# A change to a kernel

A Trainium2 kernel in Tile for eight cores. Each change is traced through the code before it is run; then its result is given, and at the end why.

## The inputs

From the reference program:

~~~python
kernel_name = 'mk_seq_preln_d1_jaxref_r8_ceedd5'
_drawn_inputs = setup_float32
def setup_float32(seed: int=0):
    np.random.seed(seed)
    _w = jnp.asarray
    def _L0_attn_setup():
        import jax, jax.numpy as jnp
        import numpy as np
        DIM = 128
        HEADS = 16
        HEAD_DIM = 64
        WINDOW = 64
        key = jax.random.key(0)
        ks = jax.random.split(key, 9)
        s = lambda fan_in: 1.0 / np.sqrt(fan_in)
        x = jax.random.normal(ks[0], (2, 256, DIM), dtype=jnp.float32)
        W1 = jax.random.uniform(ks[1], (DIM, DIM), jnp.float32, -s(DIM), s(DIM))
        b1 = jax.random.uniform(ks[2], (DIM,), jnp.float32, -s(DIM), s(DIM))
        W2 = jax.random.uniform(ks[3], (DIM, DIM), jnp.float32, -s(DIM), s(DIM))
        b2 = jax.random.uniform(ks[4], (DIM,), jnp.float32, -s(DIM), s(DIM))
        Wg = jax.random.uniform(ks[5], (3 * HEADS * HEAD_DIM, DIM), jnp.float32, -s(DIM), s(DIM))
        bg = jax.random.uniform(ks[6], (3 * HEADS * HEAD_DIM,), jnp.float32, -s(DIM), s(DIM))
        Wo = jax.random.uniform(ks[7], (DIM, HEADS * HEAD_DIM), jnp.float32, -s(HEADS * HEAD_DIM), s(HEADS * HEAD_DIM))
        bo = jax.random.uniform(ks[8], (DIM,), jnp.float32, -s(HEADS * HEAD_DIM), s(HEADS * HEAD_DIM))
        return {'x': x, 'W1': W1, 'b1': b1, 'W2': W2, 'b2': b2, 'Wg': Wg, 'bg': bg, 'Wo': Wo, 'bo': bo}
    _L0_attn_in = _L0_attn_setup()
    def _L0_ffn_setup():
        import jax, jax.numpy as jnp
        import numpy as np
        N_EMBD = 128
        N_STATE = 512
        key = jax.random.key(0)
        k_x, k_w1, k_b1, k_w2, k_b2 = jax.random.split(key, 5)
        x = jax.random.normal(k_x, (4, 256, N_EMBD), dtype=jnp.float32)
        w1 = jax.random.normal(k_w1, (N_EMBD, N_STATE), dtype=jnp.float32) * (1.0 / np.sqrt(N_EMBD))
        b1 = jax.random.normal(k_b1, (N_STATE,), dtype=jnp.float32) * 0.02
        w2 = jax.random.normal(k_w2, (N_STATE, N_EMBD), dtype=jnp.float32) * (1.0 / np.sqrt(N_STATE))
        b2 = jax.random.normal(k_b2, (N_EMBD,), dtype=jnp.float32) * 0.02
        return {'x': x, 'w1': w1, 'b1': b1, 'w2': w2, 'b2': b2}
    _L0_ffn_in = _L0_ffn_setup()
    _d = {'L0_attn_x': _L0_attn_in['x'], 'L0_attn_W1': _L0_attn_in['W1'], 'L0_attn_b1': _L0_attn_in['b1'], 'L0_attn_W2': _L0_attn_in['W2'], 'L0_attn_b2': _L0_attn_in['b2'], 'L0_attn_Wg': _L0_attn_in['Wg'], 'L0_attn_bg': _L0_attn_in['bg'], 'L0_attn_Wo': _L0_attn_in['Wo'], 'L0_attn_bo': _L0_attn_in['bo'], 'L0_ffn_w1': _L0_ffn_in['w1'], 'L0_ffn_b1': _L0_ffn_in['b1'], 'L0_ffn_w2': _L0_ffn_in['w2'], 'L0_ffn_b2': _L0_ffn_in['b2']}
    _x0 = _d['L0_attn_x']
    _d['L0_attn_x'] = jax.random.normal(jax.random.fold_in(jax.random.key(0), 1), (32, 256, 128), dtype=_x0.dtype)
    del _x0
    return _d
def setup_float32(seed=0):
    import zlib
    import numpy as np
    out = dict(_drawn_inputs(seed))
    spreads = {}
    factors = {'L0_attn_W1': 8.0,
     'L0_attn_b1': 8.0,
     'L0_attn_W2': 3.973,
     'L0_attn_b2': 2.733,
     'L0_attn_bo': 8.197,
     'L0_ffn_b1': 5.085,
     'L0_ffn_b2': 3.33}
    for name, (base, spread) in spreads.items():
        noise = np.random.default_rng([zlib.crc32(name.encode()), seed]).standard_normal(out[name].shape)
        drawn = base * np.exp(spread * noise) if base else spread * noise
        out[name] = jnp.asarray(drawn.astype(out[name].dtype))
    for name, factor in factors.items():
        out[name] = (out[name] * factor).astype(out[name].dtype)
    return out
def setup_inputs():
    return {k: jnp.asarray(v).astype(jnp.bfloat16) for k, v in setup_float32(0).items()}
~~~

## The kernel

This version passes the check below.

~~~python
import numpy as np
import ml_dtypes
from concourse import bass, mybir
from concourse.kernels.custom_comms.mesh import tile_mesh_allgather_device
F32 = mybir.dt.float32
BF = mybir.dt.bfloat16
AX = mybir.AxisListType
ALU = mybir.AluOpType
ACT = mybir.ActivationFunctionType
NB = 4
NH = 60
NEG = -1e30
GROUPS = [list(range(8))]
def input_shard_spec():
    return {"L0_attn_x": (("core_a", "core_b", "hbm"), None, None)}
def _const_tables():
    bf = ml_dtypes.bfloat16
    cq = np.zeros((128, 2, 128), np.float32)
    for i in range(192):
        r = i if i < 60 else i - 60 if i < 64 else i - 64 if i < 124 else i - 124 if i < 184 else i - 184
        cq[i % 128, i // 128, r] = 1.0
        cq[i % 128, i // 128, 64 + r] = 1.0
    aug = np.zeros((128, 6, 128), np.float32)
    j = np.arange(128)
    for g in range(2):
        for k, off in ((0, 64), (1, 124), (3, 0), (4, 60), (5, 120)):
            for r in range(NH):
                aug[64 * g + r, k, :] = np.where(j >= off + r, NEG, 0.0)
    msk = np.zeros((128, 3, 128), np.float32)
    for g in range(2):
        for r in range(64):
            msk[64 * g + r, 0, r] = 1.0
            msk[64 * g + r, 1, 64 + r] = 1.0
            msk[64 * g + r, 2, :64] = np.where(np.arange(64) >= r, NEG, 0.0)
            msk[64 * g + r, 2, 64:] = NEG
    sel = np.zeros((128, 4), np.float32)
    for g in range(2):
        for i in range(4):
            sel[64 * g + NH + i, i] = 1.0
    ident = np.eye(128, dtype=np.float32)
    return [np.ascontiguousarray(a.reshape(128, -1)).astype(bf) for a in (cq, aug, msk, ident, sel)]
def kernel(tc, ins, outs):
    nc = tc.nc
    out = outs[0]
    x = ins["L0_attn_x"]
    cq_np, aug_np, msk_np, id_np, sel_np = _const_tables()
    cq_d = nc.inline_tensor(cq_np, "c_cq")
    aug_d = nc.inline_tensor(aug_np, "c_aug")
    msk_d = nc.inline_tensor(msk_np, "c_msk")
    sel_d = nc.inline_tensor(sel_np, "c_sel")
    id_d = nc.inline_tensor(id_np, "c_id")
    with (
        tc.sbuf_pool(name="const", bufs=1) as cp,
        tc.sbuf_pool(name="work", bufs=2) as wp,
        tc.psum_pool(name="ss", bufs=2) as ssp,
        tc.psum_pool(name="mm", bufs=4) as mp,
    ):
        xs = cp.tile([128, 8, 128], BF, name="xs")
        ident = cp.tile([128, 128], BF, name="ident")
        w1n = cp.tile([128, 2, 128], BF, name="w1n")
        wgn = cp.tile([128, 3, 8, 128], BF, name="wgn")
        won = cp.tile([128, 1024], BF, name="won")
        f1 = cp.tile([128, 512], BF, name="f1")
        f2 = cp.tile([128, 4, 128], BF, name="f2")
        augb = cp.tile([128, 6, 128], BF, name="augb")
        aug = cp.tile([128, 4, 6, 128], BF, name="aug")
        sel = cp.tile([128, 4], BF, name="sel")
        self_ = cp.tile([128, 4], F32, name="self_")
        msk = cp.tile([128, 3, 128], BF, name="msk")
        cqs = [cp.tile([128, 2, 128], BF, name=f"cq{i}") for i in range(2)]
        b1 = cp.tile([128, 1], BF, name="b1")
        b2 = cp.tile([128, 1], BF, name="b2")
        bgn = cp.tile([24, 128], BF, name="bgn")
        bqs = cp.tile([128, 8], F32, name="bqs")
        bv = cp.tile([128, 8], BF, name="bv")
        fb1 = cp.tile([128, 4], BF, name="fb1")
        bo_b = cp.tile([128, 128], BF, name="bo_b")
        fb2_b = cp.tile([128, 128], BF, name="fb2_b")
        warm = cp.tile([128, 1], F32, name="warm")
        xsb = xs[:].rearrange("p (b n) d -> p b n d", n=2)
        xf = x[:, :, :].rearrange("b (p n) d -> p b n d", n=2)
        wgf = ins["L0_attn_Wg"][:, :].rearrange("(s p n) d -> p s n d", s=3, n=8)
        nc.sync.dma_start(out=xsb[:, 0], in_=xf[:, 0])
        nc.scalar.dma_start(out=ident[:], in_=id_d[:, :])
        nc.gpsimd.dma_start(out=b1[:], in_=ins["L0_attn_b1"][:].unsqueeze(1))
        nc.sync.dma_start(out=w1n[:, 0], in_=ins["L0_attn_W1"][:, :])
        nc.scalar.dma_start(out=w1n[:, 1], in_=ins["L0_attn_W2"][:, :])
        nc.sync.dma_start(out=wgn[:, 0], in_=wgf[:, 0])
        nc.scalar.dma_start(out=wgn[:, 1], in_=wgf[:, 1])
        nc.gpsimd.dma_start(out=b2[:], in_=ins["L0_attn_b2"][:].unsqueeze(1))
        nc.gpsimd.dma_start(out=bgn[:], in_=ins["L0_attn_bg"][:].rearrange("(n p) -> n p", p=128))
        nc.sync.dma_start(out=msk[:].rearrange("p a b -> p (a b)"), in_=msk_d[:, :])
        nc.sync.dma_start(out=wgn[:, 2], in_=wgf[:, 2])
        nc.sync.dma_start(out=cqs[0][:].rearrange("p a b -> p (a b)"), in_=cq_d[:, :])
        nc.sync.dma_start(out=sel[:], in_=sel_d[:, :])
        nc.sync.dma_start(out=augb[:].rearrange("p a b -> p (a b)"), in_=aug_d[:, :])
        nc.sync.dma_start(out=xsb[:, 1:4], in_=xf[:, 1:4])
        nc.sync.dma_start(out=won[:], in_=ins["L0_attn_Wo"][:, :])
        nc.gpsimd.dma_start(out=bo_b[:], in_=ins["L0_attn_bo"][:].partition_broadcast(128))
        nc.sync.dma_start(out=f1[:], in_=ins["L0_ffn_w1"][:, :])
        nc.sync.dma_start(out=f2[:], in_=ins["L0_ffn_w2"][:, :].rearrange("(p n) d -> p n d", n=4))
        nc.gpsimd.dma_start(out=fb1[:], in_=ins["L0_ffn_b1"][:].rearrange("(p n) -> p n", n=4))
        nc.gpsimd.dma_start(out=fb2_b[:], in_=ins["L0_ffn_b2"][:].partition_broadcast(128))
        nc.gpsimd.memset(warm[:], 0.0)
        nc.scalar.activation(warm[:], warm[:], ACT.Tanh)
        mhalf = cp.tile([128, 8], F32, name="mhalf")
        nc.gpsimd.memset(mhalf[:], -0.5)
        b1h = cp.tile([128, 1], F32, name="b1h")
        nc.gpsimd.tensor_scalar(b1h[:], b1[:], 0.5, None, op0=ALU.mult)
        bgp = cp.tile([24, 2, 8, 8], BF, name="bgp")
        nc.gpsimd.tensor_copy(bgp[:], bgn[:].rearrange("t (g c n) -> t g n c", g=2, n=8))
        wonp = cp.tile([128, 8, 2, 8, 8], BF, name="wonp")
        w12t = cp.tile([128, 2, 128], BF, name="w12t")
        wgt = cp.tile([128, 3, 16, 8, 8], BF, name="wgt")
        wot = cp.tile([128, 8, 128], BF, name="wot")
        ht = [cp.tile([128, 256], BF, name=f"ht{b}") for b in range(NB)]
        vbuf = [cp.tile([128, 2, 8, 65], BF, name=f"v{i}") for i in range(3)]
        pbuf = [cp.tile([128, 2, 512], BF, name=f"pb{i}") for i in range(4)]
        for v in vbuf:
            nc.gpsimd.memset(v[:, :, :, 64:65], 1.0)
        for p in pbuf:
            nc.gpsimd.memset(p[:, :, 0:64], 0.0)
        xb = cp.tile([128, 8, 128], F32, name="xb")
        outt = cp.tile([128, 8, 128], BF, name="outt")
        every = cp.tile([128, 8, 1024], BF, name="every")
        wq = lambda t: wgt[:, 0, 2 * t : 2 * t + 2].rearrange("p a b c -> p (a b c)")
        wk = lambda t: wgt[:, 1, 2 * t : 2 * t + 2].rearrange("p a b c -> p (a b c)")
        def copy(eng, dst, src):
            if eng is nc.scalar:
                nc.scalar.copy(dst, src)
            else:
                eng.tensor_copy(dst, src)
        def mtile(shape, dt, name):
            return mp.tile(shape, dt, name=name, tag="mm")
        def wg_section(s, eng):
            ps = mtile([128, 8, 128], BF, "wps")
            for n in range(8):
                nc.tensor.transpose(ps[:, n], wgn[:, s, n], ident[:])
            for hh, e in enumerate(eng):
                copy(e, wgt[:, s, 8 * hh : 8 * hh + 8], ps[:, :, 64 * hh : 64 * hh + 64].rearrange("p n (h c) -> p h n c", c=8))
        def rstd_of(mv, n, nm):
            r = wp.tile([128, n], F32, name=nm)
            nc.gpsimd.tensor_scalar(r[:], mv[:, :, 1], 1e-5, None, op0=ALU.add)
            nc.gpsimd.tensor_tensor(r[:], r[:], mhalf[:, 0:n], op=ALU.pow)
            return r
        def ln(src, nm, eng):
            st = wp.tile([128, 2, 6], F32, name="st" + nm)
            mv = wp.tile([128, 2, 2], F32, name="mv" + nm)
            for n in range(2):
                nc.vector.bn_stats(st[:, n], src[:, n])
                nc.vector.bn_aggr(mv[:, n], st[:, n])
            r = rstd_of(mv, 2, "rs" + nm)
            xn = wp.tile([128, 2, 128], BF, name="xn" + nm)
            for n in range(2):
                eng.tensor_scalar(xn[:, n], src[:, n], mv[:, n, 0:1], r[:, n : n + 1], op0=ALU.subtract, op1=ALU.mult)
            return xn
        def front(b):
            xn = ln(xs[:, 2 * b : 2 * b + 2], "1", nc.vector if b == 0 else nc.gpsimd)
            yield
            xt = wp.tile([128, 256], BF, name="xt")
            ps = mtile([128, 2, 128], BF, "tps")
            for n in range(2):
                nc.tensor.transpose(ps[:, n], xn[:, n], ident[:])
            nc.scalar.copy(xt[:].rearrange("d (p n) -> d n p", n=2), ps[:])
            yield
            z = mtile([128, 256], F32, "z")
            nc.tensor.matmul(z[:], lhsT=w12t[:, 0], rhs=xt[:], start=True, stop=True)
            th = wp.tile([128, 256], F32, name="th")
            zb = wp.tile([128, 256], F32, name="zb")
            nc.scalar.activation(th[:], z[:], ACT.Tanh, bias=b1h[:, 0:1], scale=0.5)
            if b == 0:
                nc.vector.tensor_scalar(zb[:], z[:], b1[:, 0:1], None, op0=ALU.add)
            else:
                nc.scalar.activation(zb[:], z[:], ACT.Identity, bias=b1[:, 0:1])
            uu = wp.tile([128, 256], BF, name="uu")
            if b == 0:
                nc.vector.scalar_tensor_tensor(uu[:], th[:], 1.0, zb[:], op0=ALU.add, op1=ALU.mult)
            else:
                nc.gpsimd.tensor_scalar(th[:], th[:], 1.0, None, op0=ALU.add)
                nc.gpsimd.tensor_tensor(uu[:], th[:], zb[:], op=ALU.mult)
            yield
            hp = mtile([128, 256], F32, "hp")
            nc.tensor.matmul(hp[:], lhsT=w12t[:, 1], rhs=uu[:], start=True, stop=True)
            nc.scalar.activation(ht[b][:], hp[:], ACT.Identity, bias=b2[:, 0:1], scale=0.5)
        qk = {}
        def proj(u, part):
            b, half = divmod(u, 2)
            if part == 0:
                qk[u] = (wp.tile([128, 4, 256], BF, name="qt", bufs=4), wp.tile([128, 4, 256], BF, name="kt", bufs=4))
            qt, kt = qk[u]
            kind, i = (("q", 0), ("k", 0), ("v", 0), ("q", 1), ("k", 1), ("v", 1))[part]
            if kind == "q":
                ps = mtile([128, 2, 256], F32, "qp")
                for n in range(2):
                    nc.tensor.matmul(ps[:, n], lhsT=wq(4 * half + 2 * i + n), rhs=ht[b][:], start=n == 0, stop=True, skip_group_check=True)
                for n in range(2):
                    t = 4 * half + 2 * i + n
                    nc.scalar.activation(qt[:, 2 * i + n], ps[:, n], ACT.Identity, bias=bqs[:, t : t + 1], scale=0.125)
            elif kind == "k":
                ps = mtile([128, 2, 256], F32, "kp")
                for n in range(2):
                    nc.tensor.matmul(ps[:, n], lhsT=wk(4 * half + 2 * i + n), rhs=ht[b][:], start=n == 0, stop=True, skip_group_check=True)
                nc.scalar.copy(kt[:, 2 * i : 2 * i + 2], ps[:])
            else:
                ps = mtile([128, 8, 64], F32, "vp")
                nc.tensor.matmul(
                    ps[:].rearrange("p a b -> p (a b)"),
                    lhsT=ht[b][:, 128 * i : 128 * i + 128],
                    rhs=wgt[:, 2, 8 * half : 8 * half + 8].rearrange("p a b c -> p (a b c)"),
                    start=True,
                    stop=True,
                )
                nc.scalar.copy(vbuf[u % 3][:, i, :, 0:64], ps[:])
        gs = [slice(64 * g, 64 * g + 64) for g in range(2)]
        def smax(k):
            u, i = divmod(k, 4)
            qt, kt = qk[u]
            s = ssp.tile([128, 2, 512], F32, name="s", tag="ss")
            mm = lambda g, o, l, r, st: nc.tensor.matmul(s[:, g, o], lhsT=l, rhs=r, start=st, stop=True, skip_group_check=True)
            for g in range(2):
                mm(g, slice(0, 192), qt[gs[g], i, 0:128], kt[gs[g], i, 0:192], True)
            for g in range(2):
                mm(g, slice(192, 448), qt[gs[g], i, 128:256], kt[gs[g], i, :], False)
            for g in range(2):
                mm(g, slice(64, 192), msk[gs[g], 0], msk[gs[g], 2], False)
            for g in range(2):
                mm(g, slice(384, 448), msk[gs[g], 0], msk[gs[g], 2, 0:64], False)
            for g in range(2):
                mm(g, slice(128, 192), msk[gs[g], 1], msk[gs[g], 2, 0:64], False)
            cq = cqs[u % 2]
            for qb, (lo, hi) in enumerate(((0, 192), (192, 448))):
                nc.vector.tensor_reduce(
                    cq[:, qb].rearrange("p (g c) -> p g c", g=2)[:, :, NH + i],
                    s[:, :, lo:hi],
                    axis=AX.X,
                    op=ALU.max,
                    negate=True,
                )
        zt = {}
        def zbuild(u):
            z = wp.tile([128, 256], BF, name="zt")
            ps = mtile([128, 2, 128], BF, "zps")
            for qb in range(2):
                nc.tensor.transpose(ps[:, qb], cqs[u % 2][:, qb], ident[:])
            nc.scalar.copy(z[:], ps[:].rearrange("p a b -> p (a b)"))
            zt[u] = z
        ACOLS = ((64, 124, 3, -64), (124, 184, 4, -64), (184, 256, 5, -64), (0, 60, 0, 192), (60, 64, 1, 192), (64, 256, 2, 192))
        def scoret(k):
            u, i = divmod(k, 4)
            qt, kt = qk[u]
            z = zt[u]
            s = ssp.tile([128, 2, 512], F32, name="st_", tag="ss")
            mm = lambda g, o, l, r, st: nc.tensor.matmul(s[:, g, o], lhsT=l, rhs=r, start=st, stop=True, skip_group_check=True)
            for g in range(2):
                mm(g, slice(0, 192), kt[gs[g], i, 128:256], qt[gs[g], i, 64:256], True)
            for g in range(2):
                mm(g, slice(192, 448), kt[gs[g], i, 0:128], qt[gs[g], i, :], False)
            for lo, hi, j, sh in ACOLS:
                for g in range(2):
                    mm(g, slice(lo + sh, hi + sh), aug[gs[g], i, j], z[gs[g], lo:hi], False)
            nc.scalar.activation(pbuf[k % 4][:, :, 64:512], s[:, :, 0:448], ACT.Exp)
        ot = {}
        ons = {}
        def pv(k):
            u, i = divmod(k, 4)
            p = pbuf[k % 4]
            o = mtile([128, 4, 65], F32, "o")
            v = vbuf[u % 3]
            for qb in range(2):
                for g in range(2):
                    c = 2 * qb + g
                    h = 2 * i + g
                    nc.tensor.matmul(o[:, c], lhsT=p[:, g, 256 + 128 * qb : 384 + 128 * qb], rhs=v[:, 0, h], start=c == 0, stop=False, skip_group_check=True)
                    nc.tensor.matmul(o[:, c], lhsT=p[:, g, 128 * qb : 128 * qb + 128], rhs=v[:, 1, h], start=False, stop=True, skip_group_check=True)
            rl = wp.tile([128, 4, 1], F32, name="rl")
            nc.vector.reciprocal(rl[:], o[:, :, 64:65])
            on = wp.tile([128, 4, 64], BF, name="on", bufs=3)
            nc.vector.tensor_tensor(on[:], o[:, :, 0:64], rl[:].broadcast_to([128, 4, 64]), op=ALU.mult)
            ons[k] = on
        def otr(k):
            u, i = divmod(k, 4)
            b, half = divmod(u, 2)
            on = ons.pop(k)
            if half == 0 and i == 0:
                ot[b] = wp.tile([128, 8, 256], BF, name="ot", bufs=3)
            ps = mtile([128, 2, 128], BF, "ops")
            for qb in range(2):
                nc.tensor.transpose(ps[:, qb], on[:, 2 * qb : 2 * qb + 2].rearrange("p a b -> p (a b)"), ident[:])
            nc.vector.tensor_copy(ot[b][:, 4 * half + i], ps[:].rearrange("p a b -> p (a b)"))
        mid = {}
        def tail_a(b, early=None):
            y = mtile([128, 2, 128], F32, "y")
            otb = ot[b][:].rearrange("c t (p n) -> c t n p", n=2)
            for t in range(8):
                for n in range(2):
                    nc.tensor.matmul(
                        y[:, n], lhsT=otb[:, t, n], rhs=wot[:, t],
                        start=n == 0 and t == 0, stop=t == 7, skip_group_check=True,
                    )
                if t == 6 and early is not None:
                    early()
            x2 = wp.tile([128, 2, 128], F32, name="x2")
            nc.vector.tensor_tensor(x2[:], y[:], xb[:, 2 * b : 2 * b + 2], op=ALU.add)
            yield
            xn = ln(x2, "2", nc.vector if b == NB - 1 else nc.gpsimd)
            yield
            xt = wp.tile([128, 256], BF, name="xt2", bufs=4)
            ps = mtile([128, 2, 128], BF, "tps2")
            for n in range(2):
                nc.tensor.transpose(ps[:, n], xn[:, n], ident[:])
            copy(nc.vector if b == NB - 1 else nc.scalar, xt[:], ps[:].rearrange("p a b -> p (a b)"))
            x3 = wp.tile([128, 2, 128], F32, name="x3", bufs=4)
            nc.gpsimd.tensor_tensor(x3[:], x2[:], fb2_b[:].unsqueeze(1).broadcast_to([128, 2, 128]), op=ALU.add)
            mid[b] = (xt, x3)
        f1v = f1[:].rearrange("p (c n) -> p n c", n=4)
        def tail_b(b):
            xt, x3 = mid[b]
            gt = wp.tile([128, 4, 256], BF, name="gt")
            for c2 in range(2):
                ps = mtile([128, 2, 256], F32, "fp")
                for n in range(2):
                    nc.tensor.matmul(ps[:, n], lhsT=f1v[:, 2 * c2 + n], rhs=xt[:], start=n == 0, stop=True, skip_group_check=True)
                for n in range(2):
                    c = 2 * c2 + n
                    nc.scalar.activation(gt[:, c], ps[:, n], ACT.Gelu, bias=fb1[:, c : c + 1])
            yo = mtile([128, 2, 128], F32, "yo")
            for n in range(2):
                for c in range(4):
                    nc.tensor.matmul(yo[:, n], lhsT=gt[:, c, 128 * n : 128 * n + 128], rhs=f2[:, c], start=n == 0 and c == 0, stop=c == 3, skip_group_check=True)
            nc.vector.tensor_tensor(outt[:, 2 * b : 2 * b + 2], yo[:], x3[:], op=ALU.add)
        def wo_setup():
            ps = mtile([128, 8, 128], BF, "wops")
            for t in range(8):
                nc.tensor.transpose(ps[:, t], wonp[:, t].rearrange("p g n c -> p (g n c)"), ident[:])
            nc.scalar.copy(wot[:], ps[:])
            yield
            bop = mtile([128, 128], F32, "bop")
            for t in range(8):
                nc.tensor.matmul(bop[:], lhsT=bv[:, t : t + 1].broadcast_to([128, 128]), rhs=wot[:, t], start=t == 0, stop=t == 7)
            bob = cp.tile([128, 128], F32, name="bob")
            nc.vector.tensor_tensor(bob[:], bop[:], bo_b[:], op=ALU.add)
            nc.gpsimd.tensor_tensor(xb[:], xs[:], bob[:].unsqueeze(1).broadcast_to([128, 8, 128]), op=ALU.add)
        def run(gen):
            for _ in gen:
                pass
        ps = mtile([128, 2, 128], BF, "w12ps")
        for n in range(2):
            nc.tensor.transpose(ps[:, n], w1n[:, n], ident[:])
        nc.scalar.copy(w12t[:], ps[:])
        f = front(0)
        next(f)
        wg_section(0, (nc.scalar, nc.vector))
        next(f)
        wg_section(1, (nc.scalar, nc.vector))
        next(f)
        bps = mtile([128, 24], BF, "bps")
        nc.tensor.transpose(bps[:], bgp[:].rearrange("t g n c -> t (g n c)"), ident[0:24, 0:24])
        nc.vector.tensor_scalar(bqs[:], bps[:, 0:8], 0.125, None, op0=ALU.mult)
        nc.vector.tensor_copy(bv[:], bps[:, 16:24])
        run(f)
        nc.gpsimd.tensor_copy(cqs[1][:], cqs[0][:])
        nc.gpsimd.tensor_copy(self_[:], sel[:])
        wonv = won[:].rearrange("p (t g c n) -> p t g n c", t=8, g=2, n=8)
        for i in range(4):
            nc.gpsimd.tensor_scalar(aug[:, i], augb[:], self_[:, i : i + 1], None, op0=ALU.add)
        for t in range(8):
            nc.gpsimd.tensor_copy(wonp[:, t], wonv[:, t])
        proj(0, 0)
        proj(0, 1)
        proj(0, 3)
        proj(0, 4)
        bg = []
        bg.append(front(1))
        NK = 8 * NB
        sched = {}
        for u in range(1, 2 * NB):
            for part, d in ((0, 0), (1, 1), (2, 1), (3, 2), (4, 3), (5, 3)):
                sched.setdefault(4 * u - 9 + d, []).append((u, part))
        ET = mybir.EngineType
        with tc.manual_schedule(engines={ET.PE, ET.Activation, ET.DVE}):
            for k in range(-7, NK):
                if k >= 0:
                    pv(k)
                if k >= 1:
                    otr(k - 1)
                if k % 4 == 1 and (k + 3) // 4 < 2 * NB:
                    zbuild((k + 3) // 4)
                if 0 <= k + 2 < NK:
                    scoret(k + 2)
                if k + 7 < NK:
                    smax(k + 7)
                for u, part in sched.get(k, ()):
                    proj(u, part)
                if k == -6:
                    wg_section(2, (nc.scalar, nc.vector))
                if k == -4:
                    proj(0, 2)
                if k == -3:
                    proj(0, 5)
                    bg.append(wo_setup())
                if k in (-1, 7):
                    bg.append(front((k + 1) // 8 + 2))
                if k >= 8 and k % 8 == 0:
                    bg.append(tail_a(k // 8 - 1))
                if bg:
                    if next(bg[0], 0) == 0:
                        bg.pop(0)
            while bg:
                run(bg.pop(0))
            tl = tail_a(NB - 1, lambda: otr(NK - 1))
            next(tl)
            for b in range(NB - 1):
                tail_b(b)
            run(tl)
            tail_b(NB - 1)
        tile_mesh_allgather_device(
            tc, every[:], outt[:].rearrange("p a b -> p (a b)"), "R p f -> S p R f", replica_groups=GROUPS
        )
        nc.sync.dma_start(
            out=out[:, :, :].rearrange("(r b) (p n) d -> p (r b) (n d)", r=8, n=2),
            in_=every[:].rearrange("p r (b m) -> p (r b) m", m=256),
        )
~~~

## The check

Each version is built for the chip and then run in the instruction-level simulator with its race detector on. The run must end, and the outputs must be finite and agree with the reference within bounds. A version can fail by a data race, a semaphore race, a deadlock, NaN or inf, wrong values, a read of memory that it has not written, or a refusal by the build. The simulator fills memory that was never written with NaN and refuses most reads of bytes that still belong to an earlier tile. Tile gives a tile its slot at its first write; tiles of one tag take their slots in the order in which the code first writes them, while other ready work may be reordered; a deadlock over slots is found when the kernel is built. The race detector takes semaphore waits and drains, with what follows from them, as order. Queue order serves between TensorE's matmuls and transposes, except in the row-tile case below; on another engine it does not order a compute instruction's write after an earlier compute instruction's read, whatever the distance. It also counts as data races, when nothing orders them, two engines on one PSUM bank and 32-partition quadrant, reads included; two matmuls from different row tiles of one tiling mode into one bank and quadrant; and two Pool instructions in which different Q7 cores both read or both write the same 16 partitions, the cores being counted from each operand's start partition. A wait on an engine's compute instruction covers its earlier compute instructions. Most reads of SBUF or PSUM bytes last written under another tensor's name are refused, padding included.

## Change 1, to the kernel above

~~~diff
--- before.py
+++ after.py
@@ -91,7 +91,8 @@
         nc.gpsimd.dma_start(out=bgn[:], in_=ins["L0_attn_bg"][:].rearrange("(n p) -> n p", p=128))
         nc.sync.dma_start(out=msk[:].rearrange("p a b -> p (a b)"), in_=msk_d[:, :])
         nc.sync.dma_start(out=wgn[:, 2], in_=wgf[:, 2])
-        nc.sync.dma_start(out=cqs[0][:].rearrange("p a b -> p (a b)"), in_=cq_d[:, :])
+        for c in cqs:
+            nc.sync.dma_start(out=c[:].rearrange("p a b -> p (a b)"), in_=cq_d[:, :])
         nc.sync.dma_start(out=sel[:], in_=sel_d[:, :])
         nc.sync.dma_start(out=augb[:].rearrange("p a b -> p (a b)"), in_=aug_d[:, :])
         nc.sync.dma_start(out=xsb[:, 1:4], in_=xf[:, 1:4])
@@ -143,25 +144,32 @@
             nc.gpsimd.tensor_scalar(r[:], mv[:, :, 1], 1e-5, None, op0=ALU.add)
             nc.gpsimd.tensor_tensor(r[:], r[:], mhalf[:, 0:n], op=ALU.pow)
             return r
-        def ln(src, nm, eng):
+        def ln_stats(src, nm):
             st = wp.tile([128, 2, 6], F32, name="st" + nm)
             mv = wp.tile([128, 2, 2], F32, name="mv" + nm)
             for n in range(2):
                 nc.vector.bn_stats(st[:, n], src[:, n])
+            for n in range(2):
                 nc.vector.bn_aggr(mv[:, n], st[:, n])
-            r = rstd_of(mv, 2, "rs" + nm)
+            return mv, rstd_of(mv, 2, "rs" + nm)
+        def ln_apply(src, nm, eng, mv, r):
             xn = wp.tile([128, 2, 128], BF, name="xn" + nm)
             for n in range(2):
                 eng.tensor_scalar(xn[:, n], src[:, n], mv[:, n, 0:1], r[:, n : n + 1], op0=ALU.subtract, op1=ALU.mult)
             return xn
         def front(b):
-            xn = ln(xs[:, 2 * b : 2 * b + 2], "1", nc.vector if b == 0 else nc.gpsimd)
+            src = xs[:, 2 * b : 2 * b + 2]
+            mv, r = ln_stats(src, "1")
+            yield
+            xn = ln_apply(src, "1", nc.vector if b == 0 else nc.gpsimd, mv, r)
+            yield
             yield
             xt = wp.tile([128, 256], BF, name="xt")
             ps = mtile([128, 2, 128], BF, "tps")
             for n in range(2):
                 nc.tensor.transpose(ps[:, n], xn[:, n], ident[:])
             nc.scalar.copy(xt[:].rearrange("d (p n) -> d n p", n=2), ps[:])
+            yield
             yield
             z = mtile([128, 256], F32, "z")
             nc.tensor.matmul(z[:], lhsT=w12t[:, 0], rhs=xt[:], start=True, stop=True)
@@ -178,6 +186,7 @@
             else:
                 nc.gpsimd.tensor_scalar(th[:], th[:], 1.0, None, op0=ALU.add)
                 nc.gpsimd.tensor_tensor(uu[:], th[:], zb[:], op=ALU.mult)
+            yield
             yield
             hp = mtile([128, 256], F32, "hp")
             nc.tensor.matmul(hp[:], lhsT=w12t[:, 1], rhs=uu[:], start=True, stop=True)
@@ -274,6 +283,8 @@
                     nc.tensor.matmul(o[:, c], lhsT=p[:, g, 128 * qb : 128 * qb + 128], rhs=v[:, 1, h], start=False, stop=True, skip_group_check=True)
             rl = wp.tile([128, 4, 1], F32, name="rl")
             nc.vector.reciprocal(rl[:], o[:, :, 64:65])
+            if k >= 1:
+                otr(k - 1)
             on = wp.tile([128, 4, 64], BF, name="on", bufs=3)
             nc.vector.tensor_tensor(on[:], o[:, :, 0:64], rl[:].broadcast_to([128, 4, 64]), op=ALU.mult)
             ons[k] = on
@@ -302,7 +313,10 @@
             x2 = wp.tile([128, 2, 128], F32, name="x2")
             nc.vector.tensor_tensor(x2[:], y[:], xb[:, 2 * b : 2 * b + 2], op=ALU.add)
             yield
-            xn = ln(x2, "2", nc.vector if b == NB - 1 else nc.gpsimd)
+            mv, r = ln_stats(x2, "2")
+            yield
+            xn = ln_apply(x2, "2", nc.vector if b == NB - 1 else nc.gpsimd, mv, r)
+            yield
             yield
             xt = wp.tile([128, 256], BF, name="xt2", bufs=4)
             ps = mtile([128, 2, 128], BF, "tps2")
@@ -333,6 +347,7 @@
             for t in range(8):
                 nc.tensor.transpose(ps[:, t], wonp[:, t].rearrange("p g n c -> p (g n c)"), ident[:])
             nc.scalar.copy(wot[:], ps[:])
+            yield
             yield
             bop = mtile([128, 128], F32, "bop")
             for t in range(8):
@@ -348,21 +363,21 @@
             nc.tensor.transpose(ps[:, n], w1n[:, n], ident[:])
         nc.scalar.copy(w12t[:], ps[:])
         f = front(0)
-        next(f)
+        for _ in range(4):
+            next(f)
         wg_section(0, (nc.scalar, nc.vector))
         next(f)
+        next(f)
         wg_section(1, (nc.scalar, nc.vector))
-        next(f)
         bps = mtile([128, 24], BF, "bps")
         nc.tensor.transpose(bps[:], bgp[:].rearrange("t g n c -> t (g n c)"), ident[0:24, 0:24])
         nc.vector.tensor_scalar(bqs[:], bps[:, 0:8], 0.125, None, op0=ALU.mult)
         nc.vector.tensor_copy(bv[:], bps[:, 16:24])
         run(f)
-        nc.gpsimd.tensor_copy(cqs[1][:], cqs[0][:])
         nc.gpsimd.tensor_copy(self_[:], sel[:])
         wonv = won[:].rearrange("p (t g c n) -> p t g n c", t=8, g=2, n=8)
         for i in range(4):
-            nc.gpsimd.tensor_scalar(aug[:, i], augb[:], self_[:, i : i + 1], None, op0=ALU.add)
+            nc.vector.tensor_scalar(aug[:, i], augb[:], self_[:, i : i + 1], None, op0=ALU.add)
         for t in range(8):
             nc.gpsimd.tensor_copy(wonp[:, t], wonv[:, t])
         proj(0, 0)
@@ -370,7 +385,10 @@
         proj(0, 3)
         proj(0, 4)
         bg = []
-        bg.append(front(1))
+        f = front(1)
+        for _ in range(3):
+            next(f)
+        bg.append(f)
         NK = 8 * NB
         sched = {}
         for u in range(1, 2 * NB):
@@ -381,8 +399,6 @@
             for k in range(-7, NK):
                 if k >= 0:
                     pv(k)
-                if k >= 1:
-                    otr(k - 1)
                 if k % 4 == 1 and (k + 3) // 4 < 2 * NB:
                     zbuild((k + 3) // 4)
                 if 0 <= k + 2 < NK:
@@ -398,13 +414,11 @@
                 if k == -3:
                     proj(0, 5)
                     bg.append(wo_setup())
-                if k in (-1, 7):
-                    bg.append(front((k + 1) // 8 + 2))
+                if k in (-3, 5):
+                    bg.append(front((k + 3) // 8 + 2))
                 if k >= 8 and k % 8 == 0:
                     bg.append(tail_a(k // 8 - 1))
-                if bg:
-                    if next(bg[0], 0) == 0:
-                        bg.pop(0)
+                bg = [g for g in bg if next(g, 0) is None]
             while bg:
                 run(bg.pop(0))
             tl = tail_a(NB - 1, lambda: otr(NK - 1))
~~~

### Trace

1. The hunks, in the diff's order.
   - DMA hunk: `cqs[0]` and `cqs[1]` are both loaded from `cq_d` on the sync queue.
   - `ln` is split into `ln_stats` (tags st, mv, rs) and `ln_apply` (tag xn); the two `bn_stats` now precede the two `bn_aggr`.
   - `front` gets four more yields.
   - `pv` calls `otr(k - 1)` between the reciprocal and the multiply (tags mm, on, ot).
   - `tail_a` gets two more yields, `wo_setup` one.
   - Prologue: the `next(f)` counts change, the `cqs[1]` Pool copy goes, and the four `aug` adds move from Pool to VectorE.
   - `front(1)` is advanced three times before the loop.
   - Main loop: the separate `otr` call goes, fronts start at k = -3 and 5, and every generator in `bg` advances each trip.

2. `cqs[1]`: who writes it before its first read? At k=-7, `k % 4 == 1` holds in Python and (k+3)//4 = -1, so `zbuild(-1)` transposes `cqs[1]`. The removed Pool copy used to fill it; `for c in cqs` now fills all 256 columns by DMA, in source order before that read. Tile waits on the DMA's completion, so neither unwritten bytes nor a race appears. The contents equal `cqs[0]`'s table. `smax(4)` at k=-3 then overwrites columns 60 and 124 of each half, tracked against the k=-7 transposes.

3. `ln_stats`: `st[:, n]` is [128,6] and `mv[:, n]` is [128,2] for each n. Each `bn_aggr` still reads its own stats, and `rstd_of` reads both variances afterwards. `ln_apply` gets the same `mv` and `r` as arguments. `src` is an AP slice in `front` and the tile `x2` in `tail_a`; both take `src[:, n]`, as earlier. With two slots per tag, can a held `mv1` be overwritten? `front(1)` finishes its apply before the loop, `front(2)` applies at k=-2, and `front(3)` at k=6; at most one is outstanding.

4. `front(0)` by hand. The yields are: 1 stats, 2 apply, 3 empty, 4 after `xt`, 5 empty, 6 after `uu`, 7 empty, then `hp` and the end. Four nexts reach yield 4; `w12t` was written earlier and `xt` is now issued. After `wg_section(0)`, two nexts pass 5 and run `z`, `th`, `zb`, `uu` to 6. `run(f)` passes 7 and writes `ht[0]`, before `proj(0, 0)`. `bqs` is also written before that projection. The order holds.

5. `front(1)`: three nexts give stats, apply and the empty yield. In the loop k=-7 does `xt`, -6 nothing, -5 `z` and `uu`, -4 nothing, -3 `hp` into `ht[1]`. Its first reader is `proj(2, 0)`, at 4*2-9 = -1. `front(2)`, from (-3+3)//8+2 = 2, does stats at -3, apply at -2, `xt` at 0, `z` at 2, `ht[2]` at 4; its reader is u=4 at k=7. `front(3)` is started at 5 and writes `ht[3]` at 12; its reader is u=6 at k=15. All reads come later in the code than the writes, so each carries a dependency on the right value.

6. `bg = [g for g in bg if next(g, 0) is None]`: a bare yield returns None and is kept; an exhausted generator returns 0 and is dropped. `wo_setup` issues transposes at -3, nothing at -2, and `bop` and `xb` at -1. `xb` is first read by `tail_a(0)` at k=8. `tail_a(0)` does `y` and `x2` at 8, stats at 9, apply at 10, nothing at 11, `mid[0]` at 12; batches 1 and 2 end at 20 and 28. `bg` is empty after k=31, and `mid` has entries 0 to 2 before the `tail_b` calls. `next(tl)` stops after `x2`, and `run(tl)` fills `mid[3]` before its `tail_b`.

7. `otr` inside `pv`. At k=0 it is skipped; at k=1 it pops `ons[0]`; at k=8 it handles head pair 7, so `ot[0]` is complete before `tail_a(0)` in that trip; at k=31 it does 30, and the lambda does 31 before the t=7 matmuls. No pair is missed or doubled.
   Could holding `o` across the `ops` tile close a slot cycle? PE order: matmuls of pv(k), transposes of otr(k-1). DVE order: reciprocal(k), copy of `ops`, multiply(k). The transposes need `on(k-1)`, from the previous trip's multiply, which needs nothing later. `o` and `ops` occupy two of four mm slots, and every earlier mm tile has readers already issued on ACT or DVE. No edge runs backward. `on` has three slots, and at most two are live.

8. Concurrent generators and mm slots. At k=-3 `hp` of `front(1)` and `wops` are taken in one trip. Each mm tile is written and consumed within one generator step; no mm tile is held across a yield. The only cross-engine feed is Pool: `uu` depends on `th` and `zb` two trips earlier, and `xn` on statistics issued earlier. Pool never needs a later PE, ACT or DVE instruction for these, so slot waits drain.
   PSUM: `o` and `ops` are two live tiles and sit in different banks, and the DVE reads are serialized against PE writes within a bank.

9. `aug` on VectorE: input `augb` bf16 SBUF, pointer scalar `self_[:, i : i + 1]` fp32 [128,1], output bf16 SBUF, all starting at partition 0. The Trainium skill says a VectorE scalar operand is a [P,1] value per partition, so it is legal. Each add has one SBUF tensor input, and no VectorE instruction in this kernel has two that start in different quadrants, so the two-input quadrant hang does not apply; a 2-port mode here only blocks Pool for the instruction's length. `self_` comes from a Pool copy and Tile inserts the wait. The arithmetic is still fp32 -1e30 or 0 plus 0 or 1, the same bf16 results. First reader: `scoret(0)` at k=-2, later in code; the write precedes the manual block on DVE.

10. Pool neighbours: removing the `cqs[1]` copy and the adds leaves `self_`, `wonp` and `front(1)`'s `rstd_of` and apply, all starting at partition 0, so their cores match partition for partition. The removed copy's only consumers were readers of `cqs[1]`, now covered by the DMA wait. No SBUF or PSUM tile grew.

11. Weighing: no place yields a fault. The riskiest new access is the `ops` allocation while `o` still awaits its multiply; it is closed by `ons.pop(k)` taking a tile whose multiply was issued in the preceding trip, with four mm slots. The second is `ht[b]` under the slower generators, closed by the k=-3, 4 and 12 writes ahead of k=-1, 7 and 15. The forecast is that the version passes.

Verdict before the run: it passes the check (chance of passing: 90 in 100).

### Result

The version passed the check.

## Why change 1 passed

A near version read memory that it had not written, or went out of bounds:

~~~text
concourse.bass_interp.WorkerFailure: Worker process crashed during simulation: 1 (exit code 1), 2 (exit code 1), 3 (exit code 1), 4 (exit code 1), 5 (exit code 1), 6 (exit code 1), 7 (exit code 1), 8 (exit code 1)
Worker 1 raised RuntimeError: Attempt to read data for sbuf tensor ht1_164 (id: 37) accessed memory that's uninitialized
(The other workers' errors are in this exception's `raised`, and on stderr.)
~~~

From that version to this one:

~~~diff
--- before.py
+++ after.py
@@ -386,5 +386,8 @@
         proj(0, 4)
         bg = []
-        bg.append(front(1))
+        f = front(1)
+        for _ in range(3):
+            next(f)
+        bg.append(f)
         NK = 8 * NB
         sched = {}
@@ -412,11 +415,9 @@
                     proj(0, 5)
                     bg.append(wo_setup())
-                if k in (-1, 7):
-                    bg.append(front((k + 1) // 8 + 2))
+                if k in (-3, 5):
+                    bg.append(front((k + 3) // 8 + 2))
                 if k >= 8 and k % 8 == 0:
                     bg.append(tail_a(k // 8 - 1))
-                if bg:
-                    if next(bg[0], 0) == 0:
-                        bg.pop(0)
+                bg = [g for g in bg if next(g, 0) is None]
             while bg:
                 run(bg.pop(0))
~~~

The tightest place is the lengthened `front`, now eight segments because four yields were added. Its last segment writes `ht[b]`, and `proj(2, 0)` reads `ht[1]` at k = 4*2-9 = -1.

In the near version `bg.append(front(1))` started it from nothing and `next(bg[0], 0)` gave it one segment a trip: k=-7 to 0. `ht[1]` was then written at k=0, after the read at -1. Tile orders a read only after writes already issued, so the read found unwritten bytes. The message says so of `ht1_164`; it does not name the reader, likely `proj(2, 0)`.

Here the three `next(f)` calls before the loop leave five segments, k=-7 to -3, so the write comes two trips early.

`bg = [g for g in bg if next(g, 0) is None]`, with starts at k in (-3, 5), does the same for the rest: `ht[2]` at 4 for a read at 7, `ht[3]` at 12 for 15. With the early start but the old queue, `wo_setup` would hold the head from -2 to 0 and `front(2)` would end at 8, after its read at 7 (not run).

The kernel before the change had four segments, so `front(1)` ended at k=-4. The deciding rule, write before read in issue order, is from the code, with the message as evidence.

On a chip. No chip run of this version is shown, and a pass in the simulator leaves that open.

The trace in hindsight. The forecast was right. Step 5 decided it: its eight segments and the writes at k=-3, 4 and 12 against reads at -1, 7 and 15 recount correctly, and step 6 covers the new `bg` line. Step 8 is false in "`uu` depends on `th` and `zb` two trips earlier": `th`, `zb` and `uu` are issued in one segment, k=-5 for `front(1)`; it is `hp` that reads `uu` two trips later. Step 8 is also false in "The only cross-engine feed is Pool": ScalarE writes `xt`, which the `z` matmul reads, and `th` and `zb`. The pass settles the slot doubt over `ops` taken while `o` is held, which the build decides, and for the simulator the move of `aug` to VectorE. No step rested on left-out lines.

To carry over. When yields are added to a generator that a loop advances, recount the trip in which each one makes its last write, including time spent waiting behind others in the list, and compare it with the trip of the first read.
